# A change to a kernel

A Trainium2 kernel in raw Bass. Each change is traced through the code before it is run; then its result is given, and at the end why.

## The inputs

From the reference program:

~~~python
kernel_name = 'mk_adaln_d1_jaxref_r4_91c680'
~~~

The reference program's inputs, by name, type and shape:

~~~text
L0_attn_x: float32 [16, 512, 256]
L0_attn_Wq: float32 [512, 256]
L0_attn_Wkv_down: float32 [64, 256]
L0_attn_Wk_up: float32 [512, 64]
L0_attn_Wv_up: float32 [512, 64]
L0_attn_Wo: float32 [256, 512]
L0_ffn_Wr: float32 [256, 8]
L0_ffn_br: float32 [8]
L0_ffn_W1: float32 [8, 256, 1024]
L0_ffn_b1: float32 [8, 1024]
L0_ffn_W2: float32 [8, 1024, 256]
L0_ffn_b2: float32 [8, 256]
L0_ffn_gamma: float32 [256]
L0_ffn_beta: float32 [256]
L0_ffn_token_mask: int32 [4, 512]
L0_c: float32 [16, 256]
L0_wmod: float32 [256, 1536]
~~~

## The kernel

This version passes the check below. Parts that the changes do not touch are left out, as marked.

~~~python
from contextlib import ExitStack
import concourse.bass as bass
from concourse import mybir
F32, F32R = mybir.dt.float32, mybir.dt.float32r
U32, I32 = mybir.dt.uint32, mybir.dt.int32
ALU, ACT, AX = mybir.AluOpType, mybir.ActivationFunctionType, mybir.AxisListType
P = 128
NB, T, D = 16, 512, 256
H, R = 8, 64
KC = D // P
TC = T // P
NT = NB * T
NCH = NT // P
E, F = 8, 1024
CAP = -(-NT * 5 // (E * 4))
BLK = 256
# ... lines 17 to 19 left out
class Stream:
    def __init__(self, sem, per, step, base):
        self.sem, self.per, self.step, self.base = sem, per, step, base
    def done(self, ins):
        ins.then_inc(self.sem, self.step)
    def wait(self, eng, b, k):
        value = b * (self.per * self.step) + (k + 1) * self.step + self.base
        if not isinstance(value, int) or value > self.base:
            eng.wait_ge(self.sem, value)
def start(eng, streams):
    for stream in streams:
        if stream.base:
            eng.sem_inc(stream.sem, stream.base)
# ... lines 33 to 36 left out
        self.sem, self.parity = sem, parity
    def done(self, ins):
        ins.then_inc(self.sem, 16)
    def wait(self, eng, b):
        eng.wait_ge(self.sem, b * 8 + (16 - 8 * self.parity))
class Chain:
    def __init__(self, eng, sem):
        self.eng, self.sem, self.n = eng, sem, 0
# ... lines 45 to 48 left out
def hi_lo_matmul(eng, out, lhs, rhs, first=True, last=True):
    eng.matmul(out, lhs[0], rhs[0], start=first, stop=False)
    eng.matmul(out, lhs[0], rhs[1], start=False, stop=False)
    return eng.matmul(out, lhs[1], rhs[0], start=False, stop=last)
def rsqrt_and_shift(dve, mv, v, y, t, nmr):
    newton = [
        lambda: dve.tensor_tensor(t, y, y, ALU.mult),
        lambda: dve.scalar_tensor_tensor(out=t, in0=t, scalar=-0.5, in1=v, op0=ALU.mult, op1=ALU.mult),
        lambda: dve.scalar_tensor_tensor(out=y, in0=t, scalar=1.5, in1=y, op0=ALU.add, op1=ALU.mult)]
    return [
        lambda: dve.tensor_scalar(v, mv[:, :, 1], EPS, None, ALU.add),
        lambda: dve.tensor_scalar(t.bitcast(U32), v.bitcast(U32), 1, None, ALU.logical_shift_right),
        lambda: dve.tensor_scalar(y.bitcast(U32), t.bitcast(U32), -1.0, float(RSQRT_SEED), ALU.mult, ALU.add),
        *newton, *newton, *newton,
        lambda: dve.scalar_tensor_tensor(out=nmr, in0=mv[:, :, 0], scalar=-1.0, in1=y, op0=ALU.mult, op1=ALU.mult)]
def build_program(nc, ap, out):
    top = ExitStack()
    with top:
        def sb(name, shape, dt=F32, ctx=top):
            return ctx.enter_context(nc.sbuf_tensor(name, shape, dt))
        def sem(name, ctx=top):
            return ctx.enter_context(nc.semaphore(name))
        PS = top.enter_context(nc.psum_tensor("PS", [P, 8, 512], F32))
        h2_dram = nc.dram_tensor("h2_rows", [NT + P, D], F32).ap()
        acc_dram = nc.dram_tensor("acc_rows", [NT + P, D], F32).ap()
        mod_dram = nc.dram_tensor("mod_rows", [NB, 5, D], F32).ap()
        ktab_dram = nc.dram_tensor("key_rows", [NT + P, E], F32).ap()
        m = dict(ktab_dram=ktab_dram, PS=PS, h2_dram=h2_dram, acc_dram=acc_dram, mod_dram=mod_dram)
        m["X1"] = sb("X1", [P, NCH, D])
        m["IDENT"] = sb("IDENT", [P, P])
        m["LOGITS"] = sb("LOGITS", [P, NCH, E])
        with ExitStack() as attn:
            def sba(name, shape, dt=F32):
                return sb(name, shape, dt, attn)
            for k, shape, dt in (
                    ("AH", [P, KC, H * R], F32R), ("AL", [P, KC, H * R], F32R),
                    ("DH", [P, KC, 2 * R], F32R), ("DL", [P, KC, 2 * R], F32R),
                    ("GH", [P, H // 2, D], F32R), ("GL", [P, H // 2, D], F32R),
                    ("WR", [P, KC, E], F32), ("BR", [P, E], F32),
                    ("SA", [P, KC, NB], F32), ("CA1", [P, KC, NB], F32)):
# ... lines 89 to 98 left out
def setup(nc, ap, m, sem):
    PS, IDENT = m["PS"], m["IDENT"]
    with ExitStack() as ctx:
        def sb(name, shape, dt=F32):
            return ctx.enter_context(nc.sbuf_tensor(name, shape, dt))
        C = sb("C", [NB, D]); SG = sb("SG", [NB, D]); ST = sb("STc", [P, KC, NB])
        WM = sb("WM", [P, KC, 6 * D])
        WQ = sb("WQ", [R, H, D]); WK = sb("WK", [R, H, R]); WV = sb("WV", [R, H, R])
        WO = sb("WO", [P, KC, H * R]); WOT = sb("WOT", [R, H, D]); WD = sb("WD", [R, D])
        GB = sb("GBs", [NB, 2, D])
        MR = sb("MR", [NB, 5, D])
        MA = sb("MA", [NB, 2, D]); ZERO = sb("ZERO", [P, D])
        s_in, s_w, s_id, s_out = (sem(x) for x in ("s_in", "s_w", "s_id", "s_setout"))
# ... lines 112 to 114 left out
        silu_ps = PS[:, 0, 0:KC * NB].rearrange("p (k b) -> p k b", k=KC)
        modt_ps = PS[:, 1, 0:4 * NB].rearrange("p (j b) -> p j b", j=4)
        wdt_ps = PS[:, 2, 0:KC * R].rearrange("p (k r) -> p k r", k=KC)
        with nc.Block() as block:
            @block.sync
            def _(sp):
                sp.dma_start(C[:, :], ap["L0_c"]).then_inc(s_in, 16)
                sp.dma_start(WM[:, :, :], ap["L0_wmod"].rearrange("(k p) n -> p k n", p=P)).then_inc(s_in, 16)
                for j, name in enumerate(("L0_ffn_gamma", "L0_ffn_beta")):
                    sp.dma_start(GB[:, j, :], ap[name].partition_broadcast(NB)).then_inc(s_in, 16)
# ... lines 125 to 139 left out
            def _(pool):
                pool.memset(IDENT[:, :], 0.0).then_inc(s_id, 1)
                pool.wait_ge(s_id, 1)
                pool.affine_select(out=IDENT[:, :], in_=IDENT[:, :], compare_op=ALU.not_equal, fill=1.0, base=0,
# ... lines 144 to 146 left out
            def _(act):
                act.wait_ge(s_in, 64)
# ... lines 149 to 153 left out
                for k in range(KC):
                    act.activation(m["AH"][:, k, :], PS[:, 3 + k, :], ACT.Copy, scale=float(R) ** -0.5).then_inc(s_act, 1)
# ... lines 156 to 160 left out
                for j in range(4):
                    for odd in range(2):
                        act.activation(m["GH"][odd * R:(odd + 1) * R, j, :], PS[0:R, j, odd * D:(odd + 1) * D],
# ... lines 164 to 166 left out
            def _(pe):
                pe.wait_ge(s_id, 2)
                pe.wait_ge(s_act, SILU)
                for k in range(KC):
                    last = pe.transpose(silu_ps[:, k, :], SG[:, k * P:(k + 1) * P], IDENT[0:NB, 0:NB])
                last.then_inc(s_pe, 1)
                pe.wait_ge(s_dve, 1)
                for j in range(3):
                    for k in range(KC):
                        last = pe.matmul(PS[0:NB, 5 + j, :], ST[:, k, :], WM[:, k, j * 512:(j + 1) * 512],
                                         start=(k == 0), stop=(k == KC - 1))
                last.then_inc(s_pe, 1)
                for j in range(4):
                    for k in range(KC):
                        last = pe.matmul(modt_ps[:, j, :], WM[:, k, j * P:(j + 1) * P], ST[:, k, :],
                                         start=(k == 0), stop=(k == KC - 1))
                last.then_inc(s_pe, 1)
                pe.wait_ge(s_w, 16 * 7)
                for k in range(KC):
                    last = pe.transpose(wdt_ps[:, k, :], WD[:, k * P:(k + 1) * P], IDENT[0:R, 0:R])
                last.then_inc(s_pe, 1)
                for k in range(KC):
                    for h in range(H):
                        last = pe.matmul(PS[:, 3 + k, h * R:(h + 1) * R], WQ[:, h, k * P:(k + 1) * P], WK[:, h, :],
                                         start=True, stop=True)
                last.then_inc(s_pe, 1)
# ... lines 193 to 195 left out
                for h in range(H):
                    for k in range(KC):
                        last = pe.transpose(PS[0:R, 4 + h // 2, (h % 2) * D + k * P:(h % 2) * D + (k + 1) * P],
                                            WO[:, k, h * R:(h + 1) * R], IDENT[:, :])
                last.then_inc(s_pe, 1)
                pe.wait_ge(s_act, WOT_DONE)
                for h in range(H):
                    last = pe.matmul(PS[0:R, h // 2, (h % 2) * D:(h % 2 + 1) * D], WV[:, h, :], WOT[:, h, :],
                                     start=True, stop=True)
                last.then_inc(s_pe, 1)
            @block.vector
            def _(dve):
# ... lines 208 to 212 left out
                chain(dve.tensor_scalar(m["CA1"][:, :, :], modt_ps[:, 2:4, :], 1.0, None, ALU.add))
                for j, src in enumerate((PS[0:NB, 6, 0:D], PS[0:NB, 7, D:2 * D])):
                    sign, g = MA[:, j, :], MR[:, 4 * j, :]
                    chain(dve.tensor_scalar(sign, src, 0.0, 2.0, ALU.is_ge, ALU.mult))
                    chain(dve.tensor_scalar(sign, sign, -1.0, None, ALU.add))
                    chain(dve.tensor_tensor(g, src, sign, ALU.mult))
                    chain(dve.scalar_tensor_tensor(out=g, in0=g, scalar=0.25, in1=sign, op0=ALU.max, op1=ALU.mult))
                chain(dve.tensor_scalar(MR[:, 1, :], PS[0:NB, 7, 0:D], 1.0, None, ALU.add))
                chain(dve.tensor_copy(MR[:, 2, :], PS[0:NB, 6, D:2 * D]))
# ... lines 222 to 226 left out
                for k in range(KC):
                    chain(dve.scalar_tensor_tensor(out=m["AL"][:, k, :], in0=PS[:, 3 + k, :], scalar=float(R) ** -0.5,
                                                   in1=m["AH"][:, k, :].bitcast(F32), op0=ALU.mult,
                                                   op1=ALU.subtract))
                chain(dve.tensor_tensor(MR[:, 3, :], MR[:, 4, :], GB[:, 1, :], ALU.mult))
                dve.tensor_tensor(MR[:, 4, :], MR[:, 4, :], GB[:, 0, :], ALU.mult).then_inc(s_mr, 1)
                dve.wait_ge(s_act, GH_DONE)
                for j in range(4):
                    for odd in range(2):
                        chain(dve.tensor_tensor(m["GL"][odd * R:(odd + 1) * R, j, :], PS[0:R, j, odd * D:(odd + 1) * D],
                                                m["GH"][odd * R:(odd + 1) * R, j, :].bitcast(F32), ALU.subtract))
def attention(nc, ap, m, sem, sb):
    PS, IDENT, X1, LOGITS = m["PS"], m["IDENT"], m["X1"], m["LOGITS"]
    AH, AL, DH, DL, GH, GL, WR, BR = (m[k] for k in ("AH", "AL", "DH", "DL", "GH", "GL", "WR", "BR"))
    x_rows = ap["L0_attn_x"].rearrange("b (c p) n -> p (b c) n", p=P)
    NHI, NLO = sb("NHI", [P, KC, T], F32R), sb("NLO", [P, KC, T], F32R)
    MODB = sb("MODB", [P, 4, D])
# ... lines 244 to 250 left out
    XH, XL = sb("XH", [P, H // 2, T], F32R), sb("XL", [P, H // 2, T], F32R)
    XN1, LTF, H2 = sb("XN1", [P, TC, D]), sb("LTF", [P, T]), sb("H2", [P, TC, D])
# ... lines 253 to 255 left out
    YT, GATE = sb("YT", [P, 2, D]), sb("GATE", [P, 16])
    norm = [dict(s6=sb(f"s6_{j}", [P, TC, 6]), mv=sb(f"mv_{j}", [P, TC, 2]), v=sb(f"v_{j}", [P, TC]),
                 y=sb(f"y_{j}", [P, TC]), t=sb(f"t_{j}", [P, TC]), nmr=sb(f"nmr_{j}", [P, TC])) for j in range(2)]
    streams = []
    def S(name, per, step=1, base=1):
        streams.append(Stream(sem(name), per, step, base))
        return streams[-1]
    s_st, s_mx, s_pv = S("st", UNITS), S("mx", UNITS), S("pv", UNITS)
# ... lines 264 to 300 left out
    def exists(b):
        return not isinstance(b, int) or 0 <= b < NB
# ... lines 303 to 318 left out
    def batches(eng, body, looped=NB - 4):
        for b in (-2, -1, 0):
            body(b, b % 2)
        with eng.Fori(0, looped // 2) as i:
            for j in range(2):
                body(i * 2 + (1 + j), (1 + j) % 2)
        for b in range(1 + looped, NB + 1):
            body(b, b % 2)
    with nc.Block() as block:
        @block.sync
        def _(sp):
            def load_x(b, par, row):
                sp.dma_start(X1[:, bass.ds(row, TC), :], x_rows[:, bass.ds(row, TC), :]
                             ).then_inc(s_xin[par].sem, 16)
            def body(b, par):
# ... lines 334 to 337 left out
                elif exists(b + 3):
                    row = snap(sp, (b + 3) * TC)
                    s_norm[0].wait(sp, b + 1, 2 * TC - 1)
                    load_x(b + 3, 1 - par, row)
                for n in range(UNITS):
# ... lines 343 to 348 left out
                    if n == 31 and exists(b):
                        row = snap(sp, b + 0)
                        s_gbb.wait(sp, b - 1, TC - 1)
                        sp.dma_start(MODB[:, :, :], m["mod_dram"][bass.ds(row, 1), 0:4, :].rearrange("a j n -> (a j) n").partition_broadcast(P)
# ... lines 353 to 355 left out
        def _(pool):
# ... lines 357 to 360 left out
            start(pool, streams)
            def body(b, par):
                for n in range(UNITS):
# ... lines 364 to 370 left out
                    if exists(pb):
                        if 18 <= n < 26:
                            c = (n - 18) // 2
                            if n % 2 == 0:
                                s_xn2.wait(pool, pb, c)
                                s_hmul.done(pool.tensor_tensor(H2[:, c, :], H2[:, c, :], MODB[:, 1, :], ALU.mult))
                            else:
                                s_hmul.wait(pool, pb, c)
                                s_hadd.done(pool.tensor_tensor(H2[:, c, :], H2[:, c, :], MODB[:, 2, :], ALU.add))
                        if 26 <= n < 30:
                            c = n - 26
                            x = X1[:, bass.ds(pb * TC + c, 1), :].rearrange("p c n -> p (c n)")
                            s_gbb.done(pool.tensor_tensor(x, x, MODB[:, 3, :], ALU.add))
            batches(pool, body)
        @block.scalar
        def _(act):
            def body(b, par):
                for n in range(UNITS):
# ... lines 389 to 395 left out
                    for job in JOBS.get(n, []):
# ... lines 397 to 421 left out
                        elif kind == "n1t":
# ... lines 423 to 425 left out
                            s_nf.done(act.activation(NF[:, idx, :], bank, ACT.Identity,
                                                     bias=m["SA"][:, idx, bass.ds(jb, 1)], scale=m["CA1"][:, idx, bass.ds(jb, 1)]))
                        elif kind == "h2t":
# ... lines 429 to 432 left out
                            s_h2c.done(act.activation(H2T[:, idx, :, :], bank[:, 0:D].rearrange("p (k n) -> p k n", k=KC),
                                                      ACT.Copy))
                    if n == 30 and exists(b - 1):
                        row = snap(act, (b - 1) * T)
                        s_hadd.wait(act, b - 1, TC - 1)
                        for dram in (m["h2_dram"], m["acc_dram"]):
                            rows = dram[bass.ds(row, T), :].rearrange("(c p) n -> p c n", p=P)
                            s_h2out.done(act.dma_start(rows, H2[:, :, :]))
                    if n < 4 and exists(b + 1):
# ... lines 442 to 444 left out
                        s_xn1.done(act.activation(XN1[:, c, :], X1[:, bass.ds((b + 1) * TC + c, 1), :].rearrange("p c n -> p (c n)"),
                                                  ACT.Identity, scale=norm[0]["y"][:, c:c + 1], bias=norm[0]["nmr"][:, c:c + 1]))
                    if n in (17, 18) and exists(b - 1):
                        for c in (2 * n - 34, 2 * n - 33):
# ... lines 449 to 451 left out
                            s_xn2.done(act.activation(H2[:, c, :], X1[:, bass.ds((b - 1) * TC + c, 1), :].rearrange("p c n -> p (c n)"),
                                                      ACT.Identity, scale=norm[1]["y"][:, c:c + 1], bias=norm[1]["nmr"][:, c:c + 1]))
# ... lines 454 to 460 left out
            s_h2out.wait(act, NB - 1, 1)
        @block.vector
        def _(dve):
            def gate(which, c):
                dve.memset(GATE[:, which * 8 + c:which * 8 + c + 1], 0.0)
            def norm_stats(which, nb, chunks):
                w, st = norm[which], s_norm[which]
                if chunks[0] == 0:
                    st.wait(dve, nb, -1)
                gate(which, chunks[0])
                for c in chunks:
                    st.done(dve.bn_stats(w["s6"][:, c, :], X1[:, bass.ds(nb * TC + c, 1), :].rearrange("p c n -> p (c n)")))
                st.wait(dve, nb, 2 * chunks[0] + len(chunks) - 1)
                gate(which, 4 + chunks[0])
                for c in chunks:
                    st.done(dve.bn_aggr(w["mv"][:, c, :], w["s6"][:, c, :]))
            pending = []
            def step():
                if pending:
                    pending.pop(0)()
            def norm_scale(which, nb):
                w, st = norm[which], s_norm[which]
                def queue(k, issue):
                    def go():
                        if k == 2 * TC:
                            (s_xn1, s_xn2)[which].wait(dve, nb - 1, TC - 1)
                        st.wait(dve, nb, k - 1)
                        st.done(issue())
                    pending.append(go)
                for k, issue in enumerate(rsqrt_and_shift(dve, w["mv"][:, :, :], *(w[x][:, :] for x in ("v", "y", "t", "nmr")))):
                    queue(2 * TC + k, issue)
            def normalise(b, n, place):
# ... lines 493 to 504 left out
                elif (part, place) == (1, 1):
                    s_x.wait(dve, xb, 4 * h + 1)
                    s_x.done(dve.transpose(RECT[:, :], RDEN[:, :].unsqueeze(2).broadcast_to([R, T // 32, 32])))
                elif (part, place) == (2, 0):
# ... lines 509 to 512 left out
                    s_x.done(dve.tensor_tensor(XF[odd * R:(odd + 1) * R, p % 2, :], bank[0:R, :], RECT[:, :], ALU.mult))
            def body(b, par):
                pb, pp, nb = b - 1, 1 - par, b + 2
                for n in range(UNITS):
                    normalise(b, n, 0)
                    step()
# ... lines 519 to 526 left out
                    step()
# ... lines 528 to 532 left out
                    for job in [x for x in ORDER if (at_slot(x) + LAG[x[0]]) % UNITS == n]:
# ... lines 534 to 549 left out
                        elif kind == "proj":
# ... lines 551 to 553 left out
                            s_y.done(dve.tensor_tensor(YT[:, idx % 2, :], bank[:, 0:D], MODB[:, 0, :], ALU.mult))
                            s_y.wait(dve, jb, idx)
                            x = X1[:, bass.ds(jb * TC + idx, 1), :].rearrange("p c n -> p (c n)")
                            s_x1.done(dve.tensor_tensor(x, YT[:, idx % 2, :], x, ALU.add))
# ... lines 558 to 573 left out
                        elif kind == "lg":
                            s_lg.wait(dve, jb, idx)
                            s_lgc.done(dve.tensor_tensor(
                                LOGITS[:, bass.ds(jb * TC, TC), :], bank[:, 0:TC * E].rearrange("p (c e) -> p c e", c=TC),
                                BR[:, :].unsqueeze(1).broadcast_to([P, TC, E]), ALU.add))
                    step()
# ... lines 580 to 587 left out
                    step()
            batches(dve, body)
        @block.tensor
        def _(pe):
            pe.wait_ge(s_const, 5)
            def body(b, par):
                for n in range(UNITS):
# ... lines 595 to 612 left out
                    for job in JOBS.get(n, []):
# ... lines 614 to 623 left out
                        elif kind == "q":
                            s_nhl.wait(pe, jb, 3)
                            cols = slice(2 * idx * R, 2 * (idx + 1) * R)
                            for k in range(KC):
                                last = hi_lo_matmul(pe, bank, (AH[:, k, cols], AL[:, k, cols]),
                                                    (NHI[:, k, :], NLO[:, k, :]), k == 0, k == KC - 1)
                            s_q.done(last)
                        elif kind == "lat":
                            s_nhl.wait(pe, jb, 3)
                            for k in range(KC):
                                last = hi_lo_matmul(pe, bank, (DH[:, k, :], DL[:, k, :]),
                                                    (NHI[:, k, :], NLO[:, k, :]), k == 0, k == KC - 1)
                            s_lat.done(last)
                        elif kind == "vt":
                            s_latc.wait(pe, jb, 2)
                            for c in range(TC):
                                last = pe.transpose(bank[:, c * P:(c + 1) * P], LTF[:, c * P:(c + 1) * P], IDENT[:, :])
                            s_vt.done(last)
                        elif kind == "n1t":
                            s_xn1.wait(pe, jb, TC - 1)
                            for c in range(TC):
                                last = pe.transpose(bank[:, c * P:(c + 1) * P], XN1[:, c, idx * P:(idx + 1) * P], IDENT[:, :])
                            s_n1t.done(last)
                        elif kind == "proj":
# ... lines 648 to 650 left out
                            for p in range(H // 2):
                                last = hi_lo_matmul(pe, bank[:, 0:D], (XH[:, p, rows], XL[:, p, rows]),
                                                    (GH[:, p, :], GL[:, p, :]), p == 0, p == H // 2 - 1)
                            s_proj.done(last)
                        elif kind == "h2t":
                            s_hadd.wait(pe, jb, idx)
                            for k in range(KC):
                                last = pe.transpose(bank[:, k * P:(k + 1) * P], H2[:, idx, k * P:(k + 1) * P], IDENT[:, :])
                            s_h2t.done(last)
                        elif kind == "lg":
                            s_h2c.wait(pe, jb, TC - 1)
                            for c in range(TC):
                                for k in range(KC):
                                    last = pe.matmul(bank[:, c * E:(c + 1) * E], H2T[:, c, k, :], WR[:, k, :],
                                                     start=(k == 0), stop=(k == KC - 1))
                            s_lg.done(last)
# ... lines 667 to 673 left out
                        bank = pv_bank(h)
                        pe.matmul(bank, V1[:, vp, c, :], PH[:, u % 4, :], start=(c == 0), stop=False)
                        pe.matmul(bank, V2[:, vp, c, :], PH[:, u % 4, :], start=False, stop=False)
                        s_plo.wait(pe, tb, u)
                        s_pv.done(pe.matmul(bank, V1[:, vp, c, :], PL[:, u % 4, :], start=False, stop=(c == TC - 1)))
            batches(pe, body)
def route(nc, ap, m, sem, sb):
    PS, IDENT, LOGITS = m["PS"], m["IDENT"], m["LOGITS"]
    NS = NCH // TC
# ... lines 683 to 688 stand in the diff
    RANK8 = sb("RANK8", [P, E])
    KT, JUNK, GT, EQT, SEL, SCAN, DST, ZT = (sb(x, [P, T]) for x in ("KT", "JUNK", "GT", "EQT", "SEL", "SCAN", "DST", "ZT"))
    DIFF, DIFM = sb("DIFF", [P, P], I32), sb("DIFM", [P, P], I32)
    SAME, LOWER, ONES = sb("SAME", [P, P]), sb("LOWER", [P, P]), sb("ONES", [P, P])
    BITU, BITF = sb("BITU", [P, 31], U32), sb("BITF", [P, 31])
    CAND, OFF = sb("CAND", [P, 1], U32), sb("OFF", [P, 1], U32)
    CNT = sb("CNT", [P, 8])
    ECOLI, ECOL = sb("ECOLI", [P, 1], I32), sb("ECOL", [P, 1])
    D1, D12 = sb("D1", [P, NCH]), sb("D12", [P, 2, NCH])
# ... lines 698 to 704 stand in the diff
    s_pool, s_dve, s_exp, s_key, s_tab = (sem(x) for x in ("s_rpool", "s_rdve", "s_rexp", "s_rkey", "s_rtab"))
    s_kt, s_sum, s_cnt, s_tot, s_dt = (sem(x) for x in ("s_rkt", "s_rsum", "s_rcnt", "s_rtot", "s_rdt"))
    s_ob, s_oa, s_mm, s_list, s_nb, s_dd = (sem(x) for x in ("s_rob", "s_roa", "s_rmm", "s_rlist", "s_rnb", "s_rdd"))
    s_db, s_ab, s_oe = sem("s_rdb"), sem("s_rab"), sem("s_roe")
    STEP = 5
    NBITS = 30
    POOL_CONSTS, MASKS_DONE = 7 + 2 * NBITS + 4, 3
    kt_ps = PS[:, 0, :]
    cnt_ps, off_ps, tot_ps = PS[:, 1, 0:1], PS[:, 2, 0:1], PS[:, 3, 0:1]
    dt_ps = PS[:, 4, :]
    list_ps, nb_ps = PS[:, 5, 0:SLOTC], PS[:, 6, 0:E]
    def by_expert(x):
        return x.unsqueeze(2).broadcast_to([P, NCH, E])
    with nc.Block() as block:
        @block.gpsimd
        def _(pool):
# ... lines 721 to 725 left out
            link(pool.iota(RANK8[:, :], pattern=[[-1, E]], base=E, channel_multiplier=0, allow_small_or_imprecise_dtypes=True))
            link(pool.iota(DIFF[:, :], pattern=[[1, P]], base=P, channel_multiplier=-1))
            link(pool.iota(ECOLI[:, :], pattern=[[0, 1]], base=0, channel_multiplier=1))
            link(pool.iota(IOT[:, :], pattern=[[1, P]], base=0, channel_multiplier=0, allow_small_or_imprecise_dtypes=True))
            link(pool.iota(SPARE[:, :], pattern=[[0, 1]], base=NT + 1, channel_multiplier=1, allow_small_or_imprecise_dtypes=True))
            for j in range(2):
                link(pool.iota(TOK1[:, j, :].rearrange("p (a b) -> p a b", a=TC), pattern=[[P, TC], [TC * P, NS]], base=1,
                               channel_multiplier=1, allow_small_or_imprecise_dtypes=True))
            for k in range(NBITS):
                pool.memset(BITU[:, k:k + 1], 1 << (NBITS - 1 - k)).then_inc(s_pool, 1)
                pool.memset(BITF[:, k:k + 1], float(1 << (NBITS - 1 - k))).then_inc(s_pool, 1)
            pool.memset(BITU[:, NBITS:], 0).then_inc(s_pool, 1)
# ... lines 738 to 748 stand in the diff
            act.activation(EX[:, :], DEN[:, :], ACT.Exp).then_inc(s_exp, 1)
            act.wait_ge(s_kt, 1)
            act.activation(KT[:, :], kt_ps, ACT.Copy).then_inc(s_exp, 1)
        @block.sync
        def _(sp):
            sp.wait_ge(s_key, TC)
            rows = ktab[0:NT, :].rearrange("(c q p) e -> q p c e", p=P, q=TC)
            for q in range(TC):
                sp.dma_start(rows[q], KEY[:, q, :, :]).then_inc(s_tab, 16)
            sp.wait_ge(s_pool, POOL_CONSTS)
            sp.dma_start(ktab[NT:NT + P, :], ZP[:, 0:E]).then_inc(s_tab, 16)
            sp.wait_ge(s_tab, 16 * (TC + 1))
        @block.tensor
        def _(pe):
            pe.wait_ge(s_key, TC)
            for q in range(TC):
                last = pe.transpose(kt_ps[:, q * P:(q + 1) * P], KEY[:, q, :, :].rearrange("p c e -> p (c e)"), IDENT[:, :])
            last.then_inc(s_kt, 1)
            pe.wait_ge(s_dve, MASKS_DONE)
            with pe.Fori(0, NBITS) as i:
                pe.wait_ge(s_cnt, i + 1)
                pe.matmul(cnt_ps, SAME[:, :], CNT[:, 0:1], start=True, stop=True).then_inc(s_sum, 1)
            pe.wait_ge(s_tot, 1)
            pe.matmul(tot_ps, SAME[:, :], CNT[:, 1:2], start=True, stop=True)
            pe.matmul(off_ps, LOWER[:, :], CNT[:, 2:3], start=True, stop=True).then_inc(s_sum, 1)
            pe.wait_ge(s_tot, 2)
            pe.matmul(tot_ps, SAME[:, :], CNT[:, 3:4], start=True, stop=True)
            pe.matmul(off_ps, LOWER[:, :], CNT[:, 3:4], start=True, stop=True).then_inc(s_sum, 1)
            pe.wait_ge(s_tot, 3)
            for q in range(TC):
                last = pe.transpose(dt_ps[:, q * P:(q + 1) * P], DST[:, q * P:(q + 1) * P], IDENT[:, :])
# ... lines 780 to 792 stand in the diff
            n = [0]
            def link(ins):
                ins.then_inc(s_dve, 1)
                n[0] += 1
                dve.wait_ge(s_dve, n[0])
            dve.wait_ge(s_pool, 7)
            link(dve.tensor_scalar(DIFM[:, :], DIFF[:, :], E - 1, None, ALU.bitwise_and))
            link(dve.tensor_scalar(SAME[:, :], DIFM[:, :], 0.0, None, ALU.is_equal))
            link(dve.scalar_tensor_tensor(out=LOWER[:, :], in0=DIFF[:, :], scalar=float(P), in1=SAME[:, :],
                                          op0=ALU.is_gt, op1=ALU.mult))
            rank8 = RANK8[:, :].unsqueeze(1).broadcast_to([P, NCH, E])
            link(dve.tensor_reduce(M1[:, :], LOGITS[:, :, :], AX.X, ALU.max))
            link(dve.tensor_tensor(EQ[:, :, :], LOGITS[:, :, :], by_expert(M1[:, :]), ALU.is_equal))
            link(dve.tensor_tensor(EQ[:, :, :], EQ[:, :, :], rank8, ALU.mult))
            link(dve.tensor_reduce(I1[:, :], EQ[:, :, :], AX.X, ALU.max))
            link(dve.tensor_tensor(OH1[:, :, :], rank8, by_expert(I1[:, :]), ALU.is_equal))
            link(dve.scalar_tensor_tensor(out=L2[:, :, :], in0=OH1[:, :, :], scalar=-3.0e38, in1=LOGITS[:, :, :],
                                          op0=ALU.mult, op1=ALU.add))
# ... lines 811 to 813 left out
            link(dve.tensor_tensor(EQ[:, :, :], L2[:, :, :], by_expert(M2[:, :]), ALU.is_equal))
            link(dve.tensor_tensor(EQ[:, :, :], EQ[:, :, :], rank8, ALU.mult))
            link(dve.tensor_reduce(I2[:, :], EQ[:, :, :], AX.X, ALU.max))
            link(dve.tensor_tensor(OH2[:, :, :], rank8, by_expert(I2[:, :]), ALU.is_equal))
            dve.wait_ge(s_exp, 1)
            link(dve.tensor_scalar(DEN[:, :], EX[:, :], 1.0, None, ALU.add))
            link(dve.reciprocal(W1[:, :], DEN[:, :]))
            link(dve.tensor_tensor(W2[:, :], EX[:, :], W1[:, :], ALU.mult))
            link(dve.tensor_tensor(EQ[:, :, :], OH1[:, :, :], OH2[:, :, :], ALU.add))
            link(dve.tensor_tensor(OH1[:, :, :], OH1[:, :, :], by_expert(W1[:, :]), ALU.mult))
            link(dve.tensor_tensor(OH2[:, :, :], OH2[:, :, :], by_expert(W2[:, :]), ALU.mult))
            link(dve.tensor_tensor(OH1[:, :, :], OH1[:, :, :], OH2[:, :, :], ALU.add))
            for q in range(TC):
                dve.scalar_tensor_tensor(out=KEY[:, q, :, :], in0=EQ[:, q::TC, :], scalar=-1.0, in1=OH1[:, q::TC, :],
                                         op0=ALU.add, op1=ALU.add).then_inc(s_key, 1)
# ... lines 829 to 831 left out
            with dve.Fori(0, NBITS // STEP) as i:
                for r in range(STEP):
                    bit = i * STEP + r
                    dve.wait_ge(s_db, bit + 1)
                    dve.tensor_scalar(JUNK[:, :], KT[:, :], CAND[:, :].bitcast(F32), None, ALU.is_ge, ALU.add,
                                      accum_out=CNT[:, 0:1]).then_inc(s_cnt, 1)
                    dve.wait_ge(s_sum, bit + 1)
                    dve.tensor_scalar(OFF[:, :], cnt_ps, float(CAP), BITF[:, bass.ds(bit, 1)], ALU.is_lt, ALU.mult).then_inc(s_ab, 1)
                    dve.wait_ge(s_ab, bit + 1)
                    dve.scalar_tensor_tensor(out=CAND[:, :], in0=CAND[:, :], scalar=OFF[:, :], in1=BITU[:, bass.ds(bit + 1, 1)],
# ... lines 842 to 844 left out
            link(dve.tensor_scalar(GT[:, :], KT[:, :], thr, None, ALU.is_gt, ALU.add, accum_out=CNT[:, 1:2]))
            link(dve.tensor_scalar(EQT[:, :], KT[:, :], thr, None, ALU.is_equal, ALU.add, accum_out=CNT[:, 2:3]))
            dve.sem_inc(s_tot, 1)
            link(dve.tensor_tensor_scan(SCAN[:, :], EQT[:, :], ZT[:, :], 0.0, ALU.add, ALU.add))
            link(dve.tensor_scalar(ECOLI[:, :], ECOLI[:, :], E - 1, None, ALU.bitwise_and))
            link(dve.tensor_scalar(ECOL[:, :], ECOLI[:, :], float(CAP), float(-1 - BIG), ALU.mult, ALU.add))
            dve.wait_ge(s_sum, NBITS + 1)
            link(dve.tensor_scalar(CNT[:, 4:5], tot_ps, -1.0, float(CAP), ALU.mult, ALU.add))
            link(dve.tensor_tensor(CNT[:, 4:5], CNT[:, 4:5], off_ps, ALU.subtract))
            link(dve.scalar_tensor_tensor(out=SEL[:, :], in0=SCAN[:, :], scalar=CNT[:, 4:5], in1=EQT[:, :],
                                          op0=ALU.is_le, op1=ALU.mult))
            link(dve.tensor_tensor(SEL[:, :], SEL[:, :], GT[:, :], ALU.add))
            link(dve.tensor_reduce(CNT[:, 3:4], SEL[:, :], AX.X, ALU.add))
            dve.sem_inc(s_tot, 1)
            link(dve.tensor_tensor_scan(SCAN[:, :], SEL[:, :], ZT[:, :], 0.0, ALU.add, ALU.add))
            dve.wait_ge(s_sum, NBITS + 2)
            link(dve.tensor_tensor(CNT[:, 5:6], ECOL[:, :], off_ps, ALU.add))
            link(dve.scalar_tensor_tensor(out=DST[:, :], in0=SCAN[:, :], scalar=CNT[:, 5:6], in1=SEL[:, :],
                                          op0=ALU.add, op1=ALU.mult))
            link(dve.tensor_scalar(CNT[:, 6:7], tot_ps, 0.0, None, ALU.is_gt))
            for j in range(1, -(-CAP // BLK)):
                link(dve.scalar_tensor_tensor(out=CNT[:, 6:7], in0=tot_ps, scalar=float(j * BLK), in1=CNT[:, 6:7],
                                              op0=ALU.is_gt, op1=ALU.add))
            link(dve.tensor_scalar(NBD[:, :], IDENT[:, 0:E], CNT[:, 6:7], None, ALU.mult))
# ... lines 869 to 874 left out
            link(dve.tensor_tensor_scan(cum, nb, z, 0.0, ALU.add, ALU.add))
            link(dve.tensor_tensor_scan(cua, act_, z, 0.0, ALU.add, ALU.add))
            link(dve.tensor_tensor(cum, cum, nb, ALU.subtract))
            link(dve.tensor_tensor(cua, cua, act_, ALU.subtract))
            for j, row in enumerate((nb, cum, cua)):
                link(dve.tensor_copy(m["INFO"][:, j * E:(j + 1) * E], row))
            dve.wait_ge(s_dt, 1)
            by_tok = dt_ps.rearrange("p (n e) -> p n e", e=E)
            link(dve.tensor_reduce(D12[:, 0, :], by_tok, AX.X, ALU.min))
            link(dve.tensor_tensor(EQ[:, :, :], by_tok, by_expert(D12[:, 0, :]), ALU.is_equal))
            link(dve.scalar_tensor_tensor(out=EQ[:, :, :], in0=EQ[:, :, :], scalar=float(BIG), in1=by_tok,
                                          op0=ALU.mult, op1=ALU.add))
            link(dve.tensor_reduce(D12[:, 1, :], EQ[:, :, :], AX.X, ALU.min))
            link(dve.tensor_scalar(DI[:, :], D12[:, :, :].rearrange("p j n -> p (j n)"), float(BIG), None, ALU.add))
            link(dve.tensor_scalar(AI[:, :], DI[:, :], 7, None, ALU.logical_shift_right))
            link(dve.tensor_scalar(BI[:, :], DI[:, :], P - 1, None, ALU.bitwise_and))
# ... lines 891 to 904 stand in the diff
def experts(nc, ap, m, sem, sb):
    PS, IDENT, IDX, INFO = m["PS"], m["IDENT"], m["IDX"], m["INFO"]
    FC, BT = F // P, BLK // P
    MAXB = CAP // BLK
    GATES_USED = 4 + BT
    assert CAP % BLK == 0
    W1F, W2F = sb("W1F", [P, KC, F]), sb("W2F", [P, FC, D])
    W1H, W1L = sb("W1H", [P, KC, F], F32R), sb("W1L", [P, KC, F], F32R)
    W2H, W2L = sb("W2H", [P, FC, D], F32R), sb("W2L", [P, FC, D], F32R)
    B1R, B1, B2 = sb("B1R", [E * FC, P]), sb("B1", [P, E * FC]), sb("B2", [P, E, D])
    XG, GK, TOKG, TOKS = sb("XG", [P, BT, D]), sb("GK", [P, BT, E]), sb("TOKG", [P, BT], U32), sb("TOKS", [P, BT], U32)
    XTH, XTL = sb("XTH", [P, KC, BLK], F32R), sb("XTL", [P, KC, BLK], F32R)
    HF, HH, HL = sb("HF", [P, 4, BLK]), sb("HH", [P, 4, BLK], F32R), sb("HL", [P, 4, BLK], F32R)
    YS, GATES, GATE = sb("YS", [P, BT, D]), sb("GATES", [P, BT]), sb("GATEp", [P, GATES_USED + 1])
    streams = []
    def S(name, per, step=1, base=1):
        streams.append(Stream(sem(name), per, step, base))
        return streams[-1]
# ... lines 923 to 933 left out
    def y_bank(t):
        return PS[:, 5 + t, 0:D]
    def each(eng, expert, block):
        with eng.Fori(0, E) as e:
            nb = eng.value_load(INFO[0:1, bass.ds(e, 1)], min_val=0, max_val=MAXB)
            g0 = eng.value_load(INFO[0:1, bass.ds(e + E, 1)], min_val=0, max_val=E * MAXB)
            a = eng.value_load(INFO[0:1, bass.ds(e + 2 * E, 1)], min_val=0, max_val=E)
            with eng.If(nb > 0):
                if expert is not None:
                    expert(e, a, g0)
                if block is not None:
                    with eng.Fori(0, nb) as k:
                        block(e, a, g0 + k, k)
    with nc.Block() as blk:
        @blk.sync
        def _(sp):
# ... lines 950 to 953 left out
            def expert(e, a, g):
                k_row, f_row = sp.snap(e * KC), sp.snap(e * FC)
                s_w1l.wait(sp, a, -1)
                s_w1.done(sp.dma_start(W1F[:, :, :], w1[:, bass.ds(k_row, KC), :]))
                s_w2l.wait(sp, a, -1)
                s_w2.done(sp.dma_start(W2F[:, :, :], w2[:, bass.ds(f_row, FC), :]))
            each(sp, expert, None)
        @blk.gpsimd
        def _(pool):
            start(pool, streams)
            pool.iota(TOKS[:, :].bitcast(I32), pattern=[[0, BT]], base=NT, channel_multiplier=1).then_inc(s_init, 1)
# ... lines 965 to 967 left out
            def gate(j):
                pool.tensor_tensor(GATE[:, j:j + 1], GATE[:, GATES_USED:], GATE[:, GATES_USED:], ALU.add)
            def scatter(g):
                s_y.wait(pool, g, -1)
                for t in range(BT):
# ... lines 973 to 975 left out
                    off = bass.IndirectOffsetOnAxis(ap=TOKS[:, t:t + 1], axis=0)
                    s_sc.done(pool.indirect_dma_start(out=m["acc_dram"], out_offset=off, in_=YS[:, t, :], in_offset=None,
                                                      compute_op=ALU.add))
            def block(e, a, g, k):
                s_toks.wait(pool, g, -1)
                gate(0)
                for t in range(BT):
                    s_tokg.done(pool.tensor_copy(TOKG[:, t:t + 1], IDX[:, bass.ds(e * (CAP // P) + k * BT + t, 1)]))
# ... lines 984 to 986 left out
                for t in range(BT):
                    off = bass.IndirectOffsetOnAxis(ap=TOKG[:, t:t + 1], axis=0)
# ... lines 989 to 991 left out
                for t in range(BT):
                    off = bass.IndirectOffsetOnAxis(ap=TOKG[:, t:t + 1], axis=0)
# ... lines 994 to 1005 left out
        def _(act):
# ... lines 1007 to 1012 left out
            def block(e, a, g, k):
                for f in range(FC):
                    s_m1.wait(act, g, f)
                    s_hl.wait(act, g, max(f - 4, -1))
                    s_gelu.done(act.activation(HF[:, f % 4, :], h_bank(f), ACT.Gelu, bias=B1[:, bass.ds(e * FC + f, 1)]))
# ... lines 1018 to 1022 left out
        def _(dve):
# ... lines 1024 to 1028 left out
            def block(e, a, g, k):
# ... lines 1030 to 1038 left out
                for t in range(BT):
                    s_gate.done(dve.tensor_copy(GATES[:, t:t + 1], GK[:, t, bass.ds(e, 1)]))
# ... lines 1041 to 1048 left out
                for t in range(BT):
                    s_y.done(dve.tensor_tensor(YS[:, t, :], y_bank(t), B2[:, bass.ds(e, 1), :].rearrange("p a n -> p (a n)"), ALU.add))
                s_y.wait(dve, g, BT - 1)
                s_gate.wait(dve, g, BT - 1)
                for t in range(BT):
                    s_y.done(dve.tensor_scalar(YS[:, t, :], YS[:, t, :], GATES[:, t:t + 1], None, ALU.mult))
# ... lines 1055 to 1057 left out
        def _(pe):
            def block(e, a, g, k):
                s_gx.wait(pe, g, 0)
                s_xl.wait(pe, g, -1)
                for c in range(KC):
                    for t in range(BT):
                        last = pe.transpose(xt_bank[:, c * BLK + t * P:c * BLK + (t + 1) * P], XG[:, t, c * P:(c + 1) * P], IDENT[:, :])
                s_t.done(last)
                s_w1l.wait(pe, a, 0)
                def mm1(f):
                    s_gelu.wait(pe, g, max(f - 4, -1))
                    cols = slice(f * P, (f + 1) * P)
                    for c in range(KC):
                        if f == 0:
                            s_xl.wait(pe, g, c)
                        last = hi_lo_matmul(pe, h_bank(f), (W1H[:, c, cols], W1L[:, c, cols]),
                                            (XTH[:, c, :], XTL[:, c, :]), c == 0, c == KC - 1)
                    s_m1.done(last)
                def mm2(f):
# ... lines 1077 to 1080 left out
                    for t in range(BT):
                        rows = slice(t * P, (t + 1) * P)
                        last = hi_lo_matmul(pe, y_bank(t), (HH[:, f % 4, rows], HL[:, f % 4, rows]),
                                            (W2H[:, f, :], W2L[:, f, :]), f == 0, f == FC - 1)
                    s_m2.done(last)
                for f in range(FC + 2):
                    if f < FC:
                        mm1(f)
                    if f >= 2:
                        mm2(f - 2)
            pe.wait_ge(s_b, 32)
            pe.transpose(xt_bank[:, 0:E * FC], B1R[:, :], IDENT[0:E * FC, 0:E * FC]).then_inc(s_b1t, 1)
            pe.wait_ge(s_b1, 1)
            each(pe, None, block)
def last_norm(nc, out, m, sem, sb):
# ... lines 1096 to 1102 stand in the diff
    OPS = 2 * GC + 1 + GB + RSQRT_OPS
    streams = []
    def S(name, per, step=1, base=1):
        streams.append(Stream(sem(name), per, step, base))
        return streams[-1]
    s_in = [[S(f"tin{par}{q}", 1, 16) for q in range(GB)] for par in range(2)]
    s_n, s_xn, s_mul, s_add = ([S(f"{x}{par}", per) for par in range(2)] for x, per in (
        ("tn", OPS), ("txn", GC), ("tmul", GB), ("tadd", GB)))
# ... lines 1111 to 1116 stand in the diff
            with sp.Fori(0, GROUPS // 2) as i:
# ... lines 1118 to 1125 stand in the diff
                st, k = s_n[par], 0
                s_xn[par].wait(dve, i, -1)
                for q in range(GB):
# ... lines 1129 to 1135 stand in the diff
                for c in range(GC):
                    st.done(dve.bn_aggr(MV[:, par, c, :], S6[:, par, c, :]))
                k += GC + 1
                for issue in rsqrt_and_shift(dve, MV[:, par, :, :], VAR[:, par, :], Y[:, par, :], TMP[:, par, :], NMR[:, par, :]):
                    st.wait(dve, i, k - 1)
                    st.done(issue())
                    k += 1
                assert k == OPS
# ... lines 1144 to 1150 stand in the diff
            dve.wait_ge(s_gbg, 16)
            with dve.Fori(0, GROUPS // 2 - 1) as i:
                stats(i, 1)
                scale(i, 0)
                stats(i + 1, 0)
                scale(i, 1)
            stats(GROUPS // 2 - 1, 1)
            scale(GROUPS // 2 - 1, 0)
# ... lines 1159 to 1170 stand in the diff
            start(pool, streams)
            with pool.Fori(0, GROUPS // 2) as i:
                for par in range(2):
                    for q in range(GB):
# ... lines 1175 to 1181 stand in the diff
def kernel(**inputs):
    import numpy as np
    import concourse.bacc as bacc
    from concourse.bass_utils import run_bass_kernel_spmd as run
    nc = bacc.Bacc("TRN2", target_bir_lowering=False, num_devices=1)
    arrays, aps = {}, {}
    for name, value in inputs.items():
        arrays[f"in_{name}"] = np.ascontiguousarray(value)
        aps[name] = nc.dram_tensor(f"in_{name}", arrays[f"in_{name}"].shape, mybir.dt.from_np(arrays[f"in_{name}"].dtype),
                                   kind="ExternalInput").ap()
    out = nc.dram_tensor("out_x", (NB, T, D), F32, kind="ExternalOutput").ap()
    build_program(nc, aps, out)
    return run(nc, [arrays], core_ids=[0]).results[0]["out_x"]
~~~

## The check

Each version is built for the chip and then run in the instruction-level simulator with its race detector on. The run must end, and the outputs must be finite and agree with the reference within bounds. A version can fail by a data race, a semaphore race, a deadlock, NaN or inf, wrong values, a read of memory that it has not written, or a refusal by the build. The simulator fills memory that was never written with NaN and refuses most reads of bytes that still belong to an earlier tile.

## Change 1, to the kernel above

~~~diff
--- before.py
+++ after.py
@@ -683,6 +683,7 @@
     BIG = 127 * P
     SLOTC = E * CAP // P
     RING = 8
+    STEPS = 2 * NCH // RING
     EQ, OH1, OH2, L2 = (sb(x, [P, NCH, E]) for x in ("EQ", "OH1", "OH2", "L2"))
     KEY = sb("KEY", [P, TC, NS, E])
     M1, M2, I1, I2, EX, W1, W2, DEN = (sb(x, [P, NCH]) for x in ("M1", "M2", "I1", "I2", "EX", "W1", "W2", "DENr"))
@@ -698,7 +699,8 @@
     DI, AI, BI = (sb(x, [P, 2 * NCH], U32) for x in ("DI", "AI", "BI"))
     AF, BF = sb("AF", [P, 2 * NCH]), sb("BF", [P, 2 * NCH])
     TOK1, IOT = sb("TOK1", [P, 2, NCH]), sb("IOT", [P, P])
-    OB, OE, OA, ZP = sb("OB", [P, RING, P]), sb("OE", [P, RING, SLOTC]), sb("OA", [P, RING, SLOTC]), sb("ZP", [P, P])
+    OB, OE, OA = sb("OB", [P, 2, RING, P]), sb("OE", [P, 2, RING, SLOTC]), sb("OA", [P, 2, RING, SLOTC])
+    ZP = sb("ZP", [P, P])
     SPARE, LF = sb("SPARE", [P, 1]), sb("LF", [P, SLOTC])
     NBR, NBD = sb("NBR", [1, 6, E]), sb("NBD", [P, E])
     ktab = m["ktab_dram"]
@@ -738,11 +740,14 @@
             pool.memset(ZT[:, :], 0.0).then_inc(s_pool, 1)
             pool.memset(ZP[:, :], 0.0).then_inc(s_pool, 1)
             pool.memset(ONES[:, :], 1.0).then_inc(s_pool, 1)
-            with pool.Fori(0, 2 * NCH // RING) as i:
-                pool.wait_ge(s_oe, i + 1)
-                pool.tensor_tensor(OA[:, :, :], OE[:, :, :],
-                                   TOK1[:, :, :].rearrange("p j n -> p (j n)")[:, bass.ds(i * RING, RING)].unsqueeze(2).broadcast_to([P, RING, SLOTC]),
-                                   ALU.mult).then_inc(s_oa, 1)
+            tok = TOK1[:, :, :].rearrange("p j n -> p (j n)")
+            with pool.Fori(0, STEPS // 2) as i:
+                for par in range(2):
+                    j = i * 2 + par
+                    pool.wait_ge(s_oe, j + 1)
+                    pool.tensor_tensor(OA[:, par, :, :], OE[:, par, :, :],
+                                       tok[:, bass.ds(j * RING, RING)].unsqueeze(2).broadcast_to([P, RING, SLOTC]),
+                                       ALU.mult).then_inc(s_oa, 1)
         @block.scalar
         def _(act):
             act.wait_ge(s_dd, 1)
@@ -780,13 +785,15 @@
             last.then_inc(s_dt, 1)
             pe.matmul(nb_ps, ONES[:, :], NBD[:, :], start=True, stop=True).then_inc(s_nb, 1)
             pe.wait_ge(s_pool, POOL_CONSTS)
-            for r in range(RING):
-                pe.matmul(list_ps, ZP[:, :], ZP[:, 0:SLOTC], start=(r == 0), stop=False).then_inc(s_mm, 1)
-            with pe.Fori(0, 2 * NCH // RING) as i:
-                pe.wait_ge(s_ob, i + 1)
-                pe.wait_ge(s_oa, i + 1)
-                for r in range(RING):
-                    pe.matmul(list_ps, OB[:, r, :], OA[:, r, :], start=False, stop=False).then_inc(s_mm, 1)
+            for par in range(2):
+                pe.matmul(list_ps, ZP[:, :], ZP[:, 0:SLOTC], start=(par == 0), stop=False).then_inc(s_mm, 1)
+            with pe.Fori(0, STEPS // 2) as i:
+                for par in range(2):
+                    pe.wait_ge(s_ob, i * 2 + (par + 1))
+                    pe.wait_ge(s_oa, i * 2 + (par + 1))
+                    for r in range(RING):
+                        last = pe.matmul(list_ps, OB[:, par, r, :], OA[:, par, r, :], start=False, stop=False)
+                    last.then_inc(s_mm, 1)
             pe.matmul(list_ps, ZP[:, :], ZP[:, 0:SLOTC], start=False, stop=True).then_inc(s_list, 1)
         @block.vector
         def _(dve):
@@ -891,14 +898,16 @@
             link(dve.tensor_copy(BF[:, :], BI[:, :]))
             link(dve.tensor_copy(AF[:, :], AI[:, :]))
             dve.sem_inc(s_dd, 1)
-            with dve.Fori(0, 2 * NCH // RING) as i:
-                dve.wait_ge(s_mm, (i + 1) * RING)
-                dve.tensor_tensor(OE[:, :, :], IOT[:, 0:SLOTC].unsqueeze(1).broadcast_to([P, RING, SLOTC]),
-                                  AF[:, bass.ds(i * RING, RING)].unsqueeze(2).broadcast_to([P, RING, SLOTC]),
-                                  ALU.is_equal).then_inc(s_oe, 1)
-                dve.tensor_tensor(OB[:, :, :], IOT[:, :].unsqueeze(1).broadcast_to([P, RING, P]),
-                                  BF[:, bass.ds(i * RING, RING)].unsqueeze(2).broadcast_to([P, RING, P]),
-                                  ALU.is_equal).then_inc(s_ob, 1)
+            with dve.Fori(0, STEPS // 2) as i:
+                for par in range(2):
+                    j = i * 2 + par
+                    dve.wait_ge(s_mm, j + 1)
+                    dve.tensor_tensor(OE[:, par, :, :], IOT[:, 0:SLOTC].unsqueeze(1).broadcast_to([P, RING, SLOTC]),
+                                      AF[:, bass.ds(j * RING, RING)].unsqueeze(2).broadcast_to([P, RING, SLOTC]),
+                                      ALU.is_equal).then_inc(s_oe, 1)
+                    dve.tensor_tensor(OB[:, par, :, :], IOT[:, :].unsqueeze(1).broadcast_to([P, RING, P]),
+                                      BF[:, bass.ds(j * RING, RING)].unsqueeze(2).broadcast_to([P, RING, P]),
+                                      ALU.is_equal).then_inc(s_ob, 1)
             dve.wait_ge(s_list, 1)
             link(dve.tensor_scalar(LF[:, :], list_ps, 0.0, SPARE[:, :], ALU.is_equal, ALU.mult))
             link(dve.scalar_tensor_tensor(out=m["IDX"][:, :], in0=list_ps, scalar=-1.0, in1=LF[:, :], op0=ALU.add, op1=ALU.add))
@@ -1096,7 +1105,7 @@
     X1 = m["X1"]
     GB = 4
     GC, GROUPS = GB * TC, NB // GB
-    A, GBG = sb("A", [P, 2, GC, D]), sb("GBG", [P, NB, D])
+    A, GBG = sb("A", [P, NCH, D]), sb("GBG", [P, NB, D])
     S6, MV = sb("S6", [P, 2, GC, 6]), sb("MV", [P, 2, GC, 2])
     VAR, Y, TMP, NMR = (sb(x, [P, 2, GC]) for x in ("VAR", "Yr", "TMP", "NMR"))
     GATE = sb("GATEt", [P, 2 * (GB + 1)])
@@ -1111,6 +1120,8 @@
     s_gbg, s_out = sem("tgbg"), sem("tout")
     acc_rows = m["acc_dram"][0:NT, :].rearrange("(c p) n -> p c n", p=P)
     out_rows = out.rearrange("b (c p) n -> p (b c) n", p=P)
+    def chunk(i, par, c):
+        return A[:, bass.ds((i * 2 + par) * GC + c, 1), :].rearrange("p c n -> p (c n)")
     with nc.Block() as block:
         @block.sync
         def _(sp):
@@ -1118,8 +1129,8 @@
                 for par in range(2):
                     for q in range(GB):
                         row = sp.snap((i * 2 + par) * GC + q * TC)
-                        s_add[par].wait(sp, i, -1)
-                        s_in[par][q].done(sp.dma_start(A[:, par, q * TC:(q + 1) * TC, :], acc_rows[:, bass.ds(row, TC), :]))
+                        s_n[par].wait(sp, i, -1)
+                        s_in[par][q].done(sp.dma_start(A[:, bass.ds(row, TC), :], acc_rows[:, bass.ds(row, TC), :]))
         @block.vector
         def _(dve):
             def stats(i, par):
@@ -1129,7 +1140,7 @@
                     s_in[par][q].wait(dve, i, 0)
                     st.done(dve.memset(GATE[:, par * GB + q:par * GB + q + 1], 0.0))
                     for c in range(q * TC, (q + 1) * TC):
-                        st.done(dve.bn_stats(S6[:, par, c, :], A[:, par, c, :]))
+                        st.done(dve.bn_stats(S6[:, par, c, :], chunk(i, par, c)))
                     k += TC + 1
                 st.wait(dve, i, k - 1)
                 st.done(dve.memset(GATE[:, 2 * GB + par:2 * GB + par + 1], 0.0))
@@ -1144,7 +1155,7 @@
             def scale(i, par):
                 for q in range(GB):
                     s_xn[par].wait(dve, i, (q + 1) * TC - 1)
-                    a = A[:, par, q * TC:(q + 1) * TC, :]
+                    a = A[:, bass.ds((i * 2 + par) * GC + q * TC, TC), :]
                     g = GBG[:, bass.ds((i * 2 + par) * GB + q, 1), :].broadcast_to([P, TC, D])
                     s_mul[par].done(dve.tensor_tensor(a, a, g, ALU.mult))
             stats(0, 0)
@@ -1159,12 +1170,13 @@
             scale(GROUPS // 2 - 1, 1)
         @block.scalar
         def _(act):
+            s_in[0][GB - 1].wait(act, 0, 0)
             act.dma_start(GBG[:, :, :], m["mod_dram"][:, 4, :].partition_broadcast(P)).then_inc(s_gbg, 16)
             with act.Fori(0, GROUPS // 2) as i:
                 for par in range(2):
                     s_n[par].wait(act, i, OPS - 1)
                     for c in range(GC):
-                        s_xn[par].done(act.activation(A[:, par, c, :], A[:, par, c, :], ACT.Identity, scale=Y[:, par, c:c + 1],
+                        s_xn[par].done(act.activation(chunk(i, par, c), chunk(i, par, c), ACT.Identity, scale=Y[:, par, c:c + 1],
                                                       bias=NMR[:, par, c:c + 1]))
         @block.gpsimd
         def _(pool):
@@ -1175,7 +1187,7 @@
                         row = pool.snap((i * 2 + par) * GC + q * TC)
                         s_mul[par].wait(pool, i, q)
                         x = X1[:, bass.ds(row, TC), :]
-                        s_add[par].done(pool.tensor_tensor(x, x, A[:, par, q * TC:(q + 1) * TC, :], ALU.add))
+                        s_add[par].done(pool.tensor_tensor(x, x, A[:, bass.ds(row, TC), :], ALU.add))
                         s_add[par].wait(pool, i, q)
                         pool.dma_start(out_rows[:, bass.ds(row, TC), :], x).then_inc(s_out, 16)
             pool.wait_ge(s_out, 16 * NB)
~~~

### Trace

1. Inventory, in the diff's order.
- Route adds `STEPS = 2 * NCH // RING`.
- `OB`, `OE`, `OA` gain a leading dimension of 2. `ZP` moves to its own line at the same shape.
- Pool loop: `STEPS // 2` trips of two halves, on `s_oe`, `s_oa`, `TOK1`.
- PE loop: two priming matmuls into `list_ps` (bank 5), then one `s_mm` increment per step.
- DVE loop: waits `s_mm >= j + 1` and writes half `par` of `OE` and `OB`.
- last_norm: `A` becomes `[P, NCH, D]`, with a new helper `chunk`.
- Sync load: waits on `s_n` in place of `s_add`, and writes `A` at `row`.
- `bn_stats`, scale, activation and the pool add index `A` by global chunk.
- ACT gains a wait on `s_in[0][3]` before the `GBG` load.

2. Shapes. NT = 8192, NCH = 64, RING = 8, STEPS = 16, so 8 trips of two. CAP = 1280 and SLOTC = 8*1280/128 = 80. `j*RING` runs 0 to 120, and 120+8 = 128 = 2*NCH, so `AF`, `BF` and `tok` are covered exactly. `OB[:, par, :, :]` is [P,8,128]; `OE` and `OA` halves are [P,8,80]. The broadcast operands have those same shapes. All are SBUF operands, which matters for Pool because it cannot touch PSUM.

3. Can DVE overwrite a half that is still being read? The priming matmuls take `s_mm` to 2, and step j's last matmul takes it to j+3.
- j=0 waits for 1 and j=1 waits for 2: both primed, no earlier data.
- j=2 waits for 3, which only step 0's last matmul supplies.
- j=9 waits for 10 = 7+3, so step 7 is done.
- j=15 waits for 16 = 13+3, so step 13 is done.

The wait therefore names the previous user of the same half. The increment sits only on `last`, the eighth matmul. The Trainium skill's TensorE page states that matmuls start and end in program order and that one increment on the last is sound, so all eight reads of `OB` and `OA` are finished.

4. Is Pool done reading `OE[par]` at that point? PE ran `pe.wait_ge(s_oa, i * 2 + (par + 1))` before step j-2's matmuls, so Pool's j-2 multiply had completed. Pool's write of `OA[par]` at step j follows `s_oe >= j+1`. DVE supplies that only after `s_mm >= j+1`, which puts PE's j-2 reads before it. Adjacent steps use disjoint halves. Both `OA` orders are closed by the same chain.

5. Could another increment meet these waits? Only DVE raises `s_oe` and `s_ob`, only Pool `s_oa`, only PE `s_mm`, each by one in step order. PE at step 0 needs `s_ob >= 1` and `s_oa >= 1`. DVE needs only the primed 1, so the cycle starts. At step 15 PE needs 16 of each, and sixteen are produced. The old `(i + 1) * RING` wait is gone along with its eight increments per step, so no stale count remains.

6. Accumulation. The first priming matmul has `start=(par == 0)`, which clears bank 5's written bits and writes zeros over [P,80]. The second adds zeros, and later steps add to them. The closing matmul raises `s_list` after everything before it. `ZP` is ready through `s_pool >= POOL_CONSTS` (7+60+4 = 71), a wait that stands before priming. `nb_ps` is in bank 6, outside the cleared region. DVE reads `list_ps` only after `s_list`, so no bank collision appears.

7. Space. Route grows by 4096+2560+2560 = 9216 bytes per partition. Its large residents are X1 at 64 KiB, eight [P,512] tiles at 16 KiB, and roughly 8 KiB for the `EQ` group, far under about 208 KiB. In last_norm `A` grows from 32 to 64 KiB. With `X1` 64 and `GBG` 16 that is 144 KiB plus small tiles. Whether the experts' roughly 77 KiB is released first is decided in lines 89 to 98, which are left out. `route`, `experts` and `last_norm` each receive their own `sb` argument.

8. last_norm indices: GC = 16, GROUPS = 4, and i is 0 or 1. (i,par,q) = (0,0,0) gives row 0, (0,1,2) gives 24, (1,1,3) gives 48+12 = 60, ending at 64. `chunk(1,1,15)` is 63. The sync load writes `row..row+3`, and `chunk` for c in q*4..q*4+3 names the same rows. The scale slice uses `(i * 2 + par) * GC + q * TC`, and the Pool add uses the same `row`. Every row is loaded before `bn_stats` through `s_in[par][q].wait(dve, i, 0)`. No row is reused, so removing the `s_add` wait exposes no overwrite of `A`.

9. Was the `s_add` wait also separating DMAs that share a semaphore? Trip 1's load on `s_in[par][q]` now waits for `s_n[par]` at 1*OPS + 1, meaning all of stats(0,par). Those began after `s_in[par][q]` reached 17 for every q. One DMA is therefore in flight per semaphore, as the DMA page demands. DVE's next wait, 33, needs the second full 16.

10. Does the replacement break the starting order? `s_n[par].wait(sp, 0, -1)` is 1 with a loop variable, so it is really issued. Pool's `start` raises bases in list order: the `s_in` streams, then `s_n`. All `s_in` bases thus precede `s_n`'s base, and no DMA increment outruns its base. Could DVE's own first `s_n` increment meet that 1? stats(0,par) raises `s_n[par]` only after `s_in[par][0] >= 17`, hence after a DMA issued behind sp's first `s_n[par]` wait. Later q waits repeat a value sp has already observed. At trip 1, stats(1,par) likewise cannot begin before sp passes OPS+1.

11. The new ACT wait: `s_in[0][GB - 1].wait(act, 0, 0)` is 16+1 = 17, above base, so it is issued. It needs trip 0's whole load. Trip 1's load on that semaphore follows stats(0,0), which already required 17, so its increments cannot stand in for missing ones. Deadlock question: DVE needs `s_gbg` only after stats(0,0), which waits on no ACT result, since `s_xn[par].wait(dve, 0, -1)` equals base and is skipped. ACT then issues the GBG load, and DVE proceeds.

12. In-place chain on `A`: ACT waits `s_n` at OPS-1, DVE's multiply waits `s_xn` at (q+1)*TC-1, and Pool waits `s_mul` at q. Trip 1 values are i*per higher. `Y` and `NMR` remain two-deep; `s_xn[par].wait(dve, i, -1)` holds stats(1,par) until all 16 activations of trip 0 finish. `S6` and `MV` reuse falls after trip 0's final chain op for the same reason. Pool waits `s_add` before storing `x`. Plain integer i in the outer stats and scale calls works in `bass.ds`, as in attention's unrolled batches.

13. Weighing. No race, stale count or value change was found. The riskiest new access is the DVE write into half `par` of `OE`/`OB` while PE works; `dve.wait_ge(s_mm, j + 1)` closes it with `last.then_inc(s_mm, 1)`. Next is the trip 1 load, closed by `s_n[par].wait(sp, i, -1)`. The remaining doubts are the unseen scope of SBUF allocations and the mixed-engine base on `s_n`. The forecast is a pass.

Verdict before the run: it passes the check (chance of passing: 88 in 100).

### Result

The version failed with a semaphore race.

~~~text
SemaphoreRace: DVE (I-11607) waits for semaphore $206 txn0 >= 5, which can be met by Pool (I-12099) (incremented it to 1), Activation (I-11802) (incremented it to 2), Activation (I-11811) (incremented it to 3), Activation (I-11820) (incremented it to 4), Activation (I-11829) (incremented it to 5) and also by Activation (I-11802) (incremented it to 2), Activation (I-11811) (incremented it to 3), Activation (I-11820) (incremented it to 4), Activation (I-11829) (incremented it to 5), Activation (I-11838) (incremented it to 6), Activation (I-11847) (incremented it to 7), Activation (I-11856) (incremented it to 8), Activation (I-11865) (incremented it to 9), Activation (I-11874) (incremented it to 10), Activation (I-11883) (incremented it to 11), Activation (I-11892) (incremented it to 12), Activation (I-11901) (incremented it to 13), Activation (I-11910) (incremented it to 14), Activation (I
~~~

## Trying a fix

DVE waits for 5, which fits an `s_xn` stream in `scale`: base 1 from Pool plus `TC` = 4 ACT increments. The list after "also by", cut at its end, omits Pool: ACT's further increments can replace the base, so the base is unordered against them. `start` raises `s_in`, `s_n`, `s_xn`, `s_mul`, `s_add` in that order. The old `s_add[par].wait(sp, i, -1)` put every load, and all that follows, behind the `s_xn` and `s_mul` bases. The changed line `s_n[par].wait(sp, i, -1)` proves only earlier bases; step 10 checked only those. A repair must put the `s_xn` and `s_mul` bases before the loads. Creating `s_n` last does both; restoring the `s_add` wait would also bring back trip 1's needless wait for Pool's adds.

~~~diff
--- before.py
+++ after.py
@@ -1116,6 +1116,6 @@
         return streams[-1]
     s_in = [[S(f"tin{par}{q}", 1, 16) for q in range(GB)] for par in range(2)]
-    s_n, s_xn, s_mul, s_add = ([S(f"{x}{par}", per) for par in range(2)] for x, per in (
-        ("tn", OPS), ("txn", GC), ("tmul", GB), ("tadd", GB)))
+    s_xn, s_mul, s_add, s_n = ([S(f"{x}{par}", per) for par in range(2)] for x, per in (
+        ("txn", GC), ("tmul", GB), ("tadd", GB), ("tn", OPS)))
     s_gbg, s_out = sem("tgbg"), sem("tout")
     acc_rows = m["acc_dram"][0:NT, :].rearrange("(c p) n -> p c n", p=P)
~~~

Pool now raises both `s_xn`, `s_mul` and `s_add` bases before `s_n[0]`, so sp's first load follows them, and ACT's increments follow that load through DVE. The `s_n[1]` base is last, but parity 1 loads wait for it. No count, per-stream base or buffer changes. A second fault hidden behind this one, perhaps at a left-out line, is the remaining risk; the printed trip 1 waits recount correctly, so a pass is likely. Chance of passing: 92 in 100.

The patched version passed the check.

The pass confirms that raising the `s_n` bases last closes the reported race; the patched version was not run on a chip. It cures the missing order with no new wait; all four loads of a half can still run ahead of Pool's adds. "A repair must put the `s_xn` and `s_mul` bases before the loads" is too strong: for `s_xn` it is enough that its base comes before ACT's increments, for instance by `start` on ACT. Whether `s_mul`, whose base Pool raises ahead of its own waits, needed the order too, no run shows.

## Why change 1 failed

An increment that a wait did not count is safe when it is ordered after that wait, or after the increments that the wait counted; it races only when it is ordered after neither. ACT's fifth increment was ordered neither after DVE's wait nor after Pool's base. Before the change, the first load's wait on `s_add[0]`, raised later in the list, supplied it.

On a chip, by the code's arithmetic, a late base only lowers the count: the wait then needs five activations where four suffice, and Pool's `start` waits on nothing, so no data is read early and nothing hangs. Only the checker objects; not run on a chip.

The trace in hindsight. Step 10 stopped too soon. It listed "the `s_in` streams, then `s_n`" and concluded that "no DMA increment outruns its base", but did not go on to `s_xn`, which comes after `s_n` in the list, is incremented by ACT and is waited on by DVE. Step 8 looked at the removed `s_add` wait only for an overwrite of `A`, and step 9 only for DMAs sharing a semaphore. Step 9's "Those began after `s_in[par][q]` reached 17 for every q" is wrong as worded: `stats(0, par)` begins after the load of q = 0 alone, and only its end follows all four loads; the step's conclusion needs only that end.

Step 12 took the `s_xn` values "at (q+1)*TC-1" as settled without asking which engines supply them. Step 13's conclusion that there was no race, and its forecast of a pass, were wrong. It named the "mixed-engine base on `s_n`", the wrong semaphore, for step 10 had closed that one soundly; the patched version keeps that mixed base and passes.

The printed list order, `start(pool, streams)`, and the changed sync wait were enough to show the race. The route counts in steps 2 to 6 hold on recount.

To carry over. When a wait is moved from one base-raised semaphore to another, list the order in which `start` raises the bases. For every semaphore raised after the new one, check each wait that counts its base: every increment that the wait does not count should come after the wait, or after that base and the other increments that the wait counts.
